# A change to a kernel

A Trainium2 kernel in Tile for eight cores. Each change is traced through the code before it is run; then its result is given, and at the end why.

## The inputs

From the reference program:

~~~python
kernel_name = 'mk_adaln_d1_jaxref_r8_b30915'
~~~

The reference program's inputs, by name, type and shape, before any split over the cores:

~~~text
L0_attn_x: bfloat16 [4, 256, 256]
L0_attn_Wq: bfloat16 [256, 2048]
L0_attn_Wk: bfloat16 [256, 512]
L0_attn_Wv: bfloat16 [256, 512]
L0_attn_Wo: bfloat16 [2048, 256]
L0_ffn_gate_w: bfloat16 [16, 256]
L0_ffn_sgate_w: bfloat16 [1, 256]
L0_ffn_w13: bfloat16 [16, 352, 256]
L0_ffn_w2: bfloat16 [16, 256, 176]
L0_ffn_shared_gate_up_w: bfloat16 [1408, 256]
L0_ffn_shared_down_w: bfloat16 [256, 704]
L0_c: bfloat16 [4, 256]
L0_wmod: bfloat16 [256, 1536]
~~~

## The kernel

This version passes the check below.

~~~python
import ml_dtypes
import numpy as np
from concourse import mybir, bass
from concourse.libnrt import PhysicalAddress, get_dma_mask_from_physical, logical_to_physical_core_id
BF = mybir.dt.bfloat16
F = mybir.dt.float32
ALU = mybir.AluOpType
ACT = mybir.ActivationFunctionType
AX = mybir.AxisListType
PSUM = bass.MemoryType.PSUM
POOL = mybir.EngineType.Pool
def input_shard_spec():
    b = ("core_a", "core_b")
    return {
        "L0_attn_x": (b, None, None),
        "L0_c": (b, None),
        "L0_attn_Wq": (None, "hbm"),
        "L0_attn_Wk": (None, "hbm"),
        "L0_attn_Wv": (None, "hbm"),
        "L0_attn_Wo": ("hbm", None),
        "L0_ffn_w13": ("hbm", None, None),
        "L0_ffn_w2": ("hbm", None, None),
        "L0_ffn_shared_down_w": (None, "hbm"),
    }
def _peer(arm, rank):
    lg = arm.logical - arm.logical % 8 + rank
    ph = logical_to_physical_core_id(lg, arm.node_id_4 & 1, trn_type="TRN2")
    return PhysicalAddress.from_phys(ph), get_dma_mask_from_physical(arm.pa.phys, ph)
PE, DVE, SPE, ACTE = mybir.EngineType.PE, mybir.EngineType.DVE, mybir.EngineType.SP, mybir.EngineType.Activation
def _peer_mask(arm, r):
    base = arm.logical - arm.logical % 8
    src = logical_to_physical_core_id(base + r, arm.node_id_4 & 1, trn_type="TRN2")
    dst = logical_to_physical_core_id(base, arm.node_id_4 & 1, trn_type="TRN2")
    return get_dma_mask_from_physical(src, dst)
def _consts():
    d, s = 128, 256
    inv = 1.0 / (10000.0 ** (np.arange(0, d, 2, dtype=np.float32) / d))
    fr = np.arange(s, dtype=np.float32)[:, None] * inv[None, :]
    emb = np.concatenate([fr, fr], axis=1).T
    ident = np.eye(128)
    mask = np.where(np.arange(128)[None, :] > np.arange(128)[:, None], -1e30, 0.0)
    r = d ** -0.25
    tab = np.concatenate([ident, mask, np.cos(emb) * r, np.sin(emb) * r], axis=1)
    sel = np.zeros((2, 17, 256), np.float32)
    for par in range(2):
        for p in range(128):
            sel[par, par * 8 + p // 16, p] = 1.0
        sel[par, 16, 128:] = 1.0
    return tab.astype(ml_dtypes.bfloat16), sel.astype(ml_dtypes.bfloat16)
ORDER_A = """
Kp00.P Kp10.P Km00.V Qp01.P Km10.V Ka00.G Qp10.P Qm01.V Qp00.P Ka10.G Qc10.A Vp.P Qx10.G Qm00.V
Sp010.P Ve.A Kp01.P Qm10.V Sp000.P Km01.V Sm010.V Qp11.P Ka01.G Kp11.P Sm000.V Qc11.A G1.P Se010.A
Km11.V Qx11.V Sp102.P Ka11.G Qm11.V Se000.A Sp100.P Rc01.V Sm102.V Sp112.P Dg01.G Sm100.V Se102.A Sp110.P
Rc00.V Sm112.V Dg00.G Pp010.P Se100.A Sm110.V
"""
ORDER_B = """
m2.V Pe010.A c1301.V gTp.P Se112.A g2.V Pp000.P Rc10.V g3.V Dg10.V Op01.P Pe000.A c1310.G g4.V
gTe.V c1300.V g5a.P Oe01.A Op00.P g5e.V c1311.V Pp101.P Se110.A g5b.P Pe101.V Oe00.A Rc11.V gBe.V
Pp100.P Dg11.G psi.A Wp0.P Pe100.V c20.V Pp110.P c21.A We0.V Op10.P Pe110.V snd0.G xp0.V Pp111.P
Oe10.A Pe111.A x10.V Op11.P st0.V tp08.P Oe11.A ag0.V ve0.V te08.V pw0.G Wp1.P xn0.V mT01.P
We1.V mT00.P hb0.A xp1.V snd1.G ha0.A tp04.P gu006.P te04.A Rp0.P gu010.P rmx0.V x11.V si006.A
gu002.P rd0.V st1.V si010.A rth0.A mu006.V gu008.P si002.A ag1.V rdn0.V ve1.V tp00.P rdr0.V rcs0.V
pw1.G mu002.V si008.A ree0.V gu000.P rlg0.V mu008.V te00.A xn1.V gu012.P rmr0.V res0.V rne0.V rrc0.V
mu010.V si000.A mT10.P si012.A mT11.P rcf0.V mu000.V gu004.P ha1.A hb1.V mu012.V cTp0.P gu106.P si004.A
cTe0.V mu004.V cBp0.P gu100.P si106.A cBe0.V mu106.V tp12.P co004.G si100.A co011.V Rp1.P gu102.P te12.A
rmx1.V co000.V gu104.P rd1.V si102.A mu100.V co008.G rth1.A dn0000.P mu102.V si104.A dn0001.P rdn1.V rlg1.V
dn0040.P rdr1.V mu104.V dn0041.P ree1.V rmr1.V dn0080.P res1.V rne1.V dn0081.P rrc1.V rcs1.V dn0110.P rcf1.V
dn0111.P yt00.V cTp1.P gu112.P yt01.V cTe1.A yy00.V yy01.V cBp1.P gu108.P si112.A cBe1.V sn20.G mu112.V
gu110.P co104.G si108.A co100.V mu108.V si110.A dn1000.P dn1001.P mu110.V dn1040.P co108.V dn1041.P co111.V dn1081.P
dn1080.P dn1111.P wt2.G dn1110.P yt11.V yt10.V yy11.V yy10.V ad00.V ad01.V sn21.G ad10.V ad11.V
"""
def kernel(tc, ins, outs):
    with tc.manual_schedule(engines={PE, DVE, SPE, ACTE, POOL}):
        _body(tc, ins, outs)
def _body(tc, ins, outs):
    nc = tc.nc
    V, S, G, T, SP = nc.vector, nc.scalar, nc.gpsimd, nc.tensor, nc.sync
    tab_np, sel_np = _consts()
    tab_d = nc.inline_tensor(tab_np, name="ctab")
    sel_d = nc.inline_tensor(sel_np, name="csel")
    out = outs[0]
    with tc.tile_pool(name="w", bufs=1) as wp, \
         tc.tile_pool(name="k", bufs=2) as kp, \
         tc.tile_pool(name="ps", bufs=1, space=PSUM) as pp:
        BUFS = {"a": 4, "t": 1, "o": 2, "m": 1}
        def ps(shape, dt=F, tag="a"):
            return pp.tile(shape, dt, name="ps_" + tag, tag=tag, bufs=BUFS[tag])
        def sb(shape, dt, name):
            return wp.tile(shape, dt, name=name)
        warm = sb([128, 512], BF, "warm")
        V.memset(warm[:], 0.0)
        c_sb = sb([128, 2], BF, "c_sb")
        with nc.allow_non_contiguous_dma(reason="256 values, hidden on partitions"):
            S.dma_start(out=c_sb[:], in_=ins["L0_c"][0].rearrange("(k p) -> p k", p=128))
        x_sb = sb([128, 2, 256], BF, "x_sb")
        SP.dma_start(out=x_sb[:], in_=ins["L0_attn_x"][0].rearrange("(n p) d -> p n d", p=128))
        im = sb([128, 256], BF, "im")
        SP.dma_start(out=im[:], in_=tab_d[:, 0:256])
        mhalf = sb([128, 1], F, "mhalf")
        G.memset(mhalf[:], -0.5)
        pre = sb([128, 1], F, "pre")
        S.activation(pre[:], mhalf[:], ACT.Tanh)
        wm_d = ins["L0_wmod"][:, :].rearrange("(k p) n -> p k n", p=128)
        wm = sb([128, 2, 1536], BF, "wm")
        SP.dma_start(out=wm[:, :, 0:512], in_=wm_d[:, :, 0:512])
        tk = sb([128, 2, 2, 256], BF, "tk")
        S.dma_start(out=tk[:, 0], in_=tab_d[:, 256:768].rearrange("p (c t) -> p c t", c=2))
        wk, wv, wq = sb([128, 2, 256], BF, "wk"), sb([128, 2, 256], BF, "wv"), sb([128, 2, 1024], BF, "wq")
        SP.dma_start(out=wk[:], in_=ins["L0_attn_Wk"][:, :].rearrange("(k p) n -> p k n", p=128))
        wq_d = ins["L0_attn_Wq"][:, :].rearrange("(k p) n -> p k n", p=128)
        SP.dma_start(out=wq[:, :, 0:512], in_=wq_d[:, :, 0:512])
        SP.dma_start(out=wq[:, :, 512:1024], in_=wq_d[:, :, 512:1024])
        SP.dma_start(out=wv[:], in_=ins["L0_attn_Wv"][:, :].rearrange("(k p) n -> p k n", p=128))
        SP.dma_start(out=wm[:, :, 512:1536], in_=wm_d[:, :, 512:1536])
        gate_sb = sb([17, 256], BF, "gate_sb")
        SP.dma_start(out=gate_sb[0:16, :], in_=ins["L0_ffn_gate_w"][:, :])
        SP.dma_start(out=gate_sb[16:17, :], in_=ins["L0_ffn_sgate_w"][:, :])
        wo = sb([128, 8, 256], BF, "wo")
        SP.dma_start(out=wo[:], in_=ins["L0_attn_Wo"][:, :].rearrange("(h p) n -> p h n", p=128))
        par = SP.partition_id() % 2
        sel = sb([17, 256], BF, "sel")
        SP.dma_start(out=sel[:], in_=sel_d[bass.ds(par, 1), :, :].rearrange("o e p -> (o e) p"))
        sguT = sb([128, 2, 2, 352], BF, "sguT")
        sgu_d = ins["L0_ffn_shared_gate_up_w"]
        for gu in range(2):
            SP.dma_start_transpose(out=sguT[:, :, gu, :], in_=sgu_d[bass.ds(par * 352 + gu * 704, 352), :])
        w13T = sb([128, 2, 2816], BF, "w13T")
        SP.dma_start_transpose(out=w13T[:], in_=ins["L0_ffn_w13"][:, :, :].flatten_outer_dims())
        w2n = sb([128, 8, 2, 176], BF, "w2n")
        sdn = sb([128, 2, 352], BF, "sdn")
        SP.dma_start(out=w2n[:], in_=ins["L0_ffn_w2"][:, :, :].rearrange("e (p n) i -> p e n i", n=2))
        SP.dma_start(out=sdn[:], in_=ins["L0_ffn_shared_down_w"][:, :].rearrange("(p n) i -> p n i", n=2))
        ident = im[:, 0:128]
        mask = im[:, 128:256]
        pw_ = ps([128, 512], F, "o")
        for _ in range(9):
            T.matmul(pw_[:], lhsT=warm[:, 0:128], rhs=warm[:], start=True, stop=True)
        sgn = sb([128, 2], F, "sgn")
        G.memset(sgn[0:64, 0:1], -1.0)
        G.memset(sgn[64:128, 0:1], 1.0)
        G.memset(sgn[0:64, 1:2], 1.0)
        G.memset(sgn[64:128, 1:2], -1.0)
        recv1 = [sb([128, 256], BF, f"recv1_{t}") for t in range(2)]
        recv2 = [[sb([128, 8, 128], BF, f"recv2_{t}{hf}") for hf in range(2)] for t in range(2)]
        for hf in range(2):
            V.memset(recv2[0][hf][:], 0.0)
            G.memset(recv2[1][hf][:], 0.0)
        def ln_stats(src, name, f1=None, f2=None):
            st = sb([128, 6], F, name + "st")
            V.bn_stats(st[:], src)
            if f1:
                f1()
            mv = sb([128, 2], F, name + "mv")
            V.bn_aggr(mv[:], st[:])
            if f2:
                f2()
            ve = sb([128, 1], F, name + "ve")
            V.tensor_scalar(ve[:], mv[:, 1:2], 1e-5, None, ALU.add)
            rs = sb([128, 1], F, name + "rs")
            G.tensor_tensor(rs[:], ve[:], mhalf[:], ALU.pow)
            return mv, rs
        def ln_norm(dst, src, mr):
            V.tensor_scalar(dst, src, mr[0][:, 0:1], mr[1][:], ALU.subtract, ALU.mult)
        th = sb([128, 2], F, "th")
        S.activation(th[:], c_sb[:], ACT.Tanh, scale=0.5)
        ch = sb([128, 2], F, "ch")
        identf = sb([128, 128], F, "identf")
        xh = [sb([128, 256], F, f"xh{t}") for t in range(2)]
        sc2 = sb([128, 2], F, "sc2")
        scb = sb([128, 2, 2], BF, "scb")
        mr0 = ln_stats(x_sb[:, 0, :], "l10")
        V.tensor_scalar(ch[:], c_sb[:], 0.5, None, ALU.mult)
        V.scalar_tensor_tensor(sc2[:], th[:], 1.0, ch[:], ALU.add, ALU.mult)
        mr1 = ln_stats(x_sb[:, 1, :], "l11", lambda: V.tensor_copy(scb[:, 0, :], sc2[:]),
                       lambda: V.tensor_tensor(scb[:, 1, :], sc2[:], scb[:, 0, :], ALU.subtract))
        V.tensor_copy(identf[:], ident)
        ln_norm(xh[0][:], x_sb[:, 0, :], mr0)
        S.activation(tk[:, 1, 0, :], tk[:, 0, 1, :], ACT.Copy, scale=sgn[:, 0:1])
        G.tensor_scalar(tk[:, 1, 1, :], tk[:, 0, 0, :], sgn[:, 1:2], None, ALU.mult)
        sel4 = sb([4, 4, 128], F, "sel4")
        G.tensor_copy(sel4[:], ident[0:4, 0:4].unsqueeze(2).to_broadcast([4, 4, 128]))
        kz = [(k, z) for k in range(2) for z in range(2)]
        def modcols(bases, tag):
            p = ps([128, len(bases)], F, tag)
            for j, b in enumerate(bases):
                for k, z in kz:
                    T.matmul(p[:, j:j + 1], lhsT=wm[:, k, b:b + 128], rhs=scb[:, z, k:k + 1], start=(k + z == 0), stop=(k + z == 2))
            return p
        def shift_scale(p, name):
            m = sb([128, 4], F, name)
            V.tensor_copy(m[:, 0:2], p[:, 0:2])
            V.tensor_scalar(m[:, 2:4], p[:, 2:4], 1.0, None, ALU.add)
            return m
        m1p = modcols([0, 128, 256, 384], "m")
        hT = sb([128, 2, 256], BF, "hT")
        xT = {}
        def xpose(t):
            for k in range(2):
                p = xT[t, k] = ps([128, 128], F, "a")
                T.transpose(p[:], xh[t][:, k * 128:(k + 1) * 128], identf[:])
        xpose(0)
        m1 = shift_scale(m1p, "mod1")
        ln_norm(xh[1][:], x_sb[:, 1, :], mr1)
        xpose(1)
        for t in range(2):
            V.tensor_scalar(hT[:, 0, t * 128:(t + 1) * 128], xT[t, 0][:], m1[:, 2:3], m1[:, 0:1], ALU.mult, ALU.add)
            S.activation(hT[:, 1, t * 128:(t + 1) * 128], xT[t, 1][:], ACT.Identity, bias=m1[:, 1:2], scale=m1[:, 3:4])
        steps = {}
        def step(name):
            def reg(f):
                steps[name] = f
                return f
            return reg
        def copy(e, o, i):
            (S.copy if e is S else e.tensor_copy)(o, i)
        L = {}
        kk = [sb([128, 2, 256], BF, f"kk{h}") for h in range(2)]
        v_sb = sb([128, 2, 256], BF, "v_sb")
        oT = sb([128, 2, 8, 128], BF, "oT")
        tab_k = tk[:].rearrange("p u c t -> p c u t")
        part = [sb([128, 256], BF, f"part{t}") for t in range(2)]
        xp = [sb([128, 256], F, f"xp{t}") for t in range(2)]
        x1 = [sb([128, 256], F, f"x1_{t}") for t in range(2)]
        h2T = sb([128, 2, 256], BF, "h2T")
        y = [[sb([128, 128], BF, f"y{t}{hf}") for hf in range(2)] for t in range(2)]
        mm = [sb([128, 14, 128], BF, f"mm{t}") for t in range(2)]
        hh_ = [sb([128, 14, 128], BF, f"hh{t}") for t in range(2)]
        gB = sb([128, 4, 128], F, "gB")
        gq = sb([128, 4, 4], F, "gq")
        gateT = sb([128, 2, 17], BF, "gateT")
        w13P = sb([128, 2, 2, 1408], BF, "w13P")
        w2c = sb([128, 2, 1408], BF, "w2c")
        w2T = sb([128, 14, 256], BF, "w2T")
        def tok(t):
            return slice(t * 128, (t + 1) * 128)
        def def_k(h, t):
            @step(f"Kp{h}{t}")
            def _(e):
                p = L["K", h, t] = ps([128, 2, 128], F, "a")
                for k in range(2):
                    T.matmul(p[:, 0, :], lhsT=wk[:, k, h * 128:(h + 1) * 128], rhs=hT[:, k, tok(t)], start=(k == 0), stop=(k == 1))
                for k in range(2):
                    for half in range(2):
                        T.matmul(p[half * 64:(half + 1) * 64, 1, :], lhsT=wk[:, k, h * 128 + (1 - half) * 64: h * 128 + (2 - half) * 64], rhs=hT[:, k, tok(t)], start=(k == 0), stop=(k == 1), tile_position=(0, half * 64))
            @step(f"Km{h}{t}")
            def _(e):
                tmp = L["Kt", h, t] = sb([128, 2, 2, 128], F, f"ktmp{h}{t}")
                V.tensor_tensor(tmp[:], L["K", h, t][:].unsqueeze(1).to_broadcast([128, 2, 2, 128]), tab_k[:, :, :, tok(t)], ALU.mult)
            @step(f"Ka{h}{t}")
            def _(e):
                tmp = L["Kt", h, t]
                e.tensor_tensor(kk[h][:, :, tok(t)], tmp[:, :, 0, :], tmp[:, :, 1, :], ALU.add)
        def def_q(t, g):
            a = sb([128, 4, 2, 128], BF, f"ab{t}{g}")
            L["ab", t, g] = a
            @step(f"Qp{t}{g}")
            def _(e):
                p = L["Q", t, g] = ps([128, 4, 128], F, "a")
                for i in range(4):
                    h = g * 4 + i
                    for k in range(2):
                        T.matmul(p[:, i, :], lhsT=wq[:, k, h * 128:(h + 1) * 128], rhs=hT[:, k, tok(t)], start=(k == 0), stop=(k == 1))
            def qmul(e, i0, i1, src):
                n = i1 - i0
                e.tensor_tensor(a[:, i0:i1], src.unsqueeze(2).to_broadcast([128, n, 2, 128]),
                                tk[:, 0, :, tok(t)].unsqueeze(1).to_broadcast([128, n, 2, 128]), ALU.mult)
            @step(f"Qm{t}{g}")
            def _(e):
                n = 4 if t == 0 else 2
                qmul(V, 0, n, L["Q", t, g][:, 0:n])
            if t == 1:
                qf = sb([128, 2, 128], F, f"qf{g}")
                @step(f"Qc{t}{g}")
                def _(e):
                    S.copy(qf[:], L["Q", t, g][:, 2:4])
                @step(f"Qx{t}{g}")
                def _(e):
                    qmul(e, 2, 4, qf[:])
        def def_s(t, g):
            w = 128 * (t + 1)
            n = 4 // (t + 1)
            pr, nm, ss = sb([128, 4, w], BF, f"pr{t}{g}"), sb([128, 4], F, f"nm{t}{g}"), sb([128, 4], F, f"ss{t}{g}")
            d = sb([128, 4, 128], BF, f"dg{t}{g}")
            rc = sb([128, 4], BF, f"rc{t}{g}")
            pts = [sb([128, 4, 128], BF, f"pts{t}{g}{kb}") for kb in range(t + 1)]
            def half(h0):
                @step(f"Sp{t}{g}{h0}")
                def _(e):
                    p = L["S", t, g, h0] = ps([128, n, w], F, "a")
                    for i in range(n):
                        for ci in range(2):
                            T.matmul(p[:, i, :], lhsT=L["ab", t, g][:, h0 + i, ci, :], rhs=kk[g][:, ci, 0:w], start=(ci == 0), stop=False)
                        T.matmul(p[:, i, t * 128:w], lhsT=ident, rhs=mask, start=False, stop=True)
                @step(f"Sm{t}{g}{h0}")
                def _(e):
                    V.tensor_reduce(nm[:, h0:h0 + n], L["S", t, g, h0][:], AX.X, ALU.max, negate=True)
                @step(f"Se{t}{g}{h0}")
                def _(e):
                    for i in range(n):
                        h = h0 + i
                        S.activation(pr[:, h, :], L["S", t, g, h0][:, i, :], ACT.Exp, bias=nm[:, h:h + 1], scale=1.0, accum_out=ss[:, h:h + 1])
            for h0 in range(0, 4, n):
                half(h0)
            @step(f"Rc{t}{g}")
            def _(e):
                with nc.allow_low_precision(reason="probabilities are bf16"):
                    V.reciprocal(rc[:], ss[:])
            @step(f"Dg{t}{g}")
            def _(e):
                e.tensor_tensor(d[:], ident.unsqueeze(1).to_broadcast([128, 4, 128]), rc[:].unsqueeze(2).to_broadcast([128, 4, 128]), ALU.mult)
            def ptr(kb):
                @step(f"Pp{t}{g}{kb}")
                def _(e):
                    p = L["P", t, g, kb] = ps([128, 4, 128], F, "t")
                    for h in range(4):
                        T.matmul(p[:, h, :], lhsT=pr[:, h, kb * 128:(kb + 1) * 128], rhs=d[:, h, :], start=True, stop=True)
                @step(f"Pe{t}{g}{kb}")
                def _(e):
                    copy(e, pts[kb][:], L["P", t, g, kb][:])
            for kb in range(t + 1):
                ptr(kb)
            @step(f"Op{t}{g}")
            def _(e):
                p = L["O", t, g] = ps([128, 4, 128], F, "o")
                for kb in range(t + 1):
                    T.matmul(p[:], lhsT=v_sb[:, kb, g * 128:(g + 1) * 128], rhs=pts[kb][:], start=(kb == 0), stop=(kb == t))
            @step(f"Oe{t}{g}")
            def _(e):
                copy(e, oT[:, t, g * 4:(g + 1) * 4, :], L["O", t, g][:])
        @step("Vp")
        def _(e):
            p = L["V"] = ps([128, 2, 256], F, "o")
            for t in range(2):
                for k in range(2):
                    T.matmul(p[:, t, :], lhsT=hT[:, k, tok(t)], rhs=wv[:, k, :], start=(k == 0), stop=(k == 1))
        @step("Ve")
        def _(e):
            copy(e, v_sb[:], L["V"][:])
        @step("G1")
        def _(e):
            L["G1"] = modcols([768, 896, 1024, 1152, 512, 640, 1280, 1408], "m")
        @step("m2")
        def _(e):
            L["m2"] = shift_scale(L["G1"], "mod2")
            V.tensor_copy(gq[:, 0], L["G1"][:, 4:8])
        @step("g2")
        def _(e):
            V.tensor_scalar(gq[:, 1], gq[:, 0], 0.0, 0.5, ALU.is_ge, ALU.subtract)
            V.tensor_scalar(gq[:, 2], gq[:, 0], -0.25, 0.25, ALU.max, ALU.min)
        @step("g3")
        def _(e):
            V.scalar_tensor_tensor(gq[:, 1], gq[:, 1], 0.5, gq[:, 0], ALU.mult, ALU.add)
        @step("g4")
        def _(e):
            V.tensor_tensor(gq[:, 3], gq[:, 1], gq[:, 2], ALU.subtract)
        @step("g5a")
        def _(e):
            p = L["g5"] = ps([4, 128], F, "m")
            T.transpose(p[:], gq[:, 3], identf[:])
        @step("g5e")
        def _(e):
            L["gr"] = sb([4, 128], F, "grow")
            copy(e, L["gr"][:], L["g5"][:])
        @step("g5b")
        def _(e):
            p = L["g5b"] = ps([128, 4, 128], F, "m")
            for j in range(4):
                T.matmul(p[:, j, :], lhsT=sel4[:, j, :], rhs=L["gr"][:], start=True, stop=True)
        @step("gBe")
        def _(e):
            copy(e, gB[:], L["g5b"][:])
        @step("gTp")
        def _(e):
            p = L["gT"] = ps([128, 2, 32], BF, "m")
            for k in range(2):
                T.transpose(p[:, k, 0:17], gate_sb[:, k * 128:(k + 1) * 128], ident[0:17, 0:17])
        @step("gTe")
        def _(e):
            V.tensor_copy(gateT[:], L["gT"][:, :, 0:17])
        def def_c13(k, gu):
            @step(f"c13{k}{gu}")
            def _(e):
                copy(e, w13P[:, k, gu, :].rearrange("p (e i) -> p e i", e=8),
                     w13T[:, k, :].rearrange("p (e g i) -> p e g i", e=8, g=2)[:, :, gu, :])
        def def_c2(n):
            @step(f"c2{n}")
            def _(e):
                copy(e, w2c[:, n, :].rearrange("p (e i) -> p e i", e=8), w2n[:, :, n, :])
        def def_w2t(j0):
            n = min(4, 14 - j0)
            @step(f"tp{j0:02d}")
            def _(e):
                p = L["w2", j0] = ps([128, 4, 256], BF, "t")
                for jj in range(n):
                    j = j0 + jj
                    for hh in range(2):
                        if j < 11:
                            T.transpose(p[:, jj, hh * 128:(hh + 1) * 128], w2c[:, hh, j::11], ident)
                        else:
                            c0, c1 = (j - 11) * 128, min(352, (j - 10) * 128)
                            T.transpose(p[0:c1 - c0, jj, hh * 128:(hh + 1) * 128], sdn[:, hh, c0:c1], ident)
            @step(f"te{j0:02d}")
            def _(e):
                p = L["w2", j0]
                if j0 + n < 14:
                    copy(e, w2T[:, j0:j0 + n, :], p[:, 0:n, :])
                else:
                    copy(e, w2T[:, j0:j0 + 1, :], p[:, 0:1, :])
                    copy(e, w2T[0:96, j0 + 1:j0 + 2, :], p[0:96, 1:2, :])
        def def_mid(t, cc):
            @step(f"Wp{t}")
            def _(e):
                p = L["W", t] = ps([128, 256], F, "o")
                for h in range(8):
                    T.matmul(p[:], lhsT=oT[:, t, h, :], rhs=wo[:, h, :], start=(h == 0), stop=(h == 7))
            @step(f"We{t}")
            def _(e):
                V.tensor_tensor(part[t][:], L["W", t][:], gB[:, 0:2].rearrange("p a b -> p (a b)"), ALU.mult)
            @step(f"xp{t}")
            def _(e):
                e.tensor_tensor(xp[t][:], part[t][:], x_sb[:, t, :], ALU.add)
            @step(f"snd{t}")
            def _(e):
                cc = L["cc"]
                for arm in tc.SwitchCoreId([POOL], n=256):
                    pa, m = _peer(arm, (arm.logical % 8) ^ 1)
                    L["pm"] = bin(m).count("1")
                    cc.remote_dma(recv1[t][:], part[t][:], remote_sem=cc.sems[t], pid=pa.pnc, routing_id=pa.rid, dma_engine_mask=m)
                cc.wait_inc(cc.sems[t], L["pm"], acquire=[recv1[t][:]])
            @step(f"x1{t}")
            def _(e):
                V.tensor_tensor(x1[t][:], xp[t][:], recv1[t][:], ALU.add)
            st, mv, ve, rs = (sb([128, n], F, f"l2{a}{t}") for a, n in (("st", 6), ("mv", 2), ("ve", 1), ("rs", 1)))
            xh2 = sb([128, 256], F, f"xh2{t}")
            @step(f"st{t}")
            def _(e):
                V.bn_stats(st[:], x1[t][:])
            @step(f"ag{t}")
            def _(e):
                V.bn_aggr(mv[:], st[:])
            @step(f"ve{t}")
            def _(e):
                V.tensor_scalar(ve[:], mv[:, 1:2], 1e-5, None, ALU.add)
            @step(f"pw{t}")
            def _(e):
                G.tensor_tensor(rs[:], ve[:], mhalf[:], ALU.pow)
            @step(f"xn{t}")
            def _(e):
                ln_norm(xh2[:], x1[t][:], (mv, rs))
            def mt(k):
                @step(f"mT{t}{k}")
                def _(e):
                    p = L["mT", t, k] = ps([128, 128], F, "mt"[k])
                    T.transpose(p[:], xh2[:, k * 128:(k + 1) * 128], identf[:])
            mt(0)
            mt(1)
            def hev(k):
                @step(f"h{'ab'[k]}{t}")
                def _(e):
                    m2 = L["m2"]
                    if e is S:
                        S.activation(h2T[:, k, tok(t)], L["mT", t, k][:], ACT.Identity, bias=m2[:, k:k + 1], scale=m2[:, 2 + k:3 + k])
                    else:
                        V.tensor_scalar(h2T[:, k, tok(t)], L["mT", t, k][:], m2[:, 2 + k:3 + k], m2[:, k:k + 1], ALU.mult, ALU.add)
            hev(0)
            hev(1)
        def def_router(t):
            m8, nh, tq, e_ = sb([128, 8], F, f"m8{t}"), sb([128, 1], F, f"nh{t}"), sb([128, 16], F, f"tq{t}"), sb([128, 16], F, f"re{t}")
            lg, rep, sg_, es, dn = sb([128, 16], F, f"rl{t}"), sb([128, 16], F, f"rr{t}"), sb([128, 1], F, f"rsg{t}"), sb([128, 1], F, f"res{t}"), sb([128, 16], F, f"rdn{t}")
            cf = sb([128, 17], BF, f"cf{t}")
            cT = sb([17, 128], BF, f"cT{t}")
            cB = L["cB", t] = sb([128, 2, 128], BF, f"cB{t}")
            @step(f"Rp{t}")
            def _(e):
                p = L["R", t] = ps([128, 17], F, "m")
                for k in range(2):
                    T.matmul(p[:], lhsT=h2T[:, k, tok(t)], rhs=gateT[:, k, :], start=(k == 0), stop=(k == 1))
            @step(f"rmx{t}")
            def _(e):
                V.max(m8[:], L["R", t][:, 0:16])
            @step(f"rd{t}")
            def _(e):
                V.tensor_scalar(nh[:], m8[:, 0:1], -0.5, None, ALU.mult)
            @step(f"rth{t}")
            def _(e):
                S.activation(tq[:], L["R", t][:, 0:16], ACT.Tanh, bias=nh[:], scale=0.5)
                S.activation(sg_[:], L["R", t][:, 16:17], ACT.Tanh, scale=0.5)
            @step(f"rlg{t}")
            def _(e):
                V.tensor_copy(lg[:], L["R", t][:, 0:16])
                V.memset(m8[:, 4:8], 3.0e38)
            @step(f"rmr{t}")
            def _(e):
                V.match_replace(rep[:], m8[:], lg[:], -3.0e38)
            @step(f"rne{t}")
            def _(e):
                V.tensor_tensor(rep[:], rep[:], lg[:], ALU.not_equal)
            @step(f"rdn{t}")
            def _(e):
                V.tensor_scalar(dn[:], tq[:], -1.0, 1.0, ALU.mult, ALU.add)
            @step(f"rdr{t}")
            def _(e):
                V.reciprocal(dn[:], dn[:])
            @step(f"ree{t}")
            def _(e):
                V.scalar_tensor_tensor(e_[:], tq[:], 1.0, dn[:], ALU.add, ALU.mult)
            @step(f"res{t}")
            def _(e):
                V.tensor_reduce(es[:], e_[:], AX.X, ALU.add)
            @step(f"rrc{t}")
            def _(e):
                V.reciprocal(es[:], es[:])
            @step(f"rcs{t}")
            def _(e):
                V.tensor_scalar(cf[:, 16:17], sg_[:], 0.5, 0.5, ALU.mult, ALU.add)
            @step(f"rcf{t}")
            def _(e):
                V.scalar_tensor_tensor(cf[:, 0:16], e_[:], es[:], rep[:], ALU.mult, ALU.mult)
            @step(f"cTp{t}")
            def _(e):
                p = L["cT", t] = ps([17, 128], BF, "m")
                T.transpose(p[:], cf[:], ident)
            @step(f"cTe{t}")
            def _(e):
                copy(e, cT[:], L["cT", t][:])
            @step(f"cBp{t}")
            def _(e):
                p = L["cBp", t] = ps([128, 2, 128], F, "m")
                for i in range(2):
                    T.matmul(p[:, i, :], lhsT=sel[:, i * 128:(i + 1) * 128], rhs=cT[:], start=True, stop=True)
            @step(f"cBe{t}")
            def _(e):
                copy(e, cB[:], L["cBp", t][:])
        @step("psi")
        def _(e):
            z = sb([128, 1], F, "zsi")
            S.activation(z[:], mhalf[:], ACT.Silu)
        def def_gu(t, j0):
            sg = sb([128, 2, 128], BF, f"sg{t}{j0}")
            parts = [(0, 2, 128)] if j0 + 1 < 13 else [(0, 1, 128), (1, 2, 96)]
            @step(f"gu{t}{j0:02d}")
            def _(e):
                pg = L["gu", t, j0] = ps([128, 2, 2, 128], F, "a")
                for jj in range(2):
                    j = j0 + jj
                    for g_ in range(2):
                        for k in range(2):
                            if j < 11:
                                w_ = w13P[:, k, g_, j::11]
                                o_ = pg[:, g_, jj, :]
                            else:
                                c0, c1 = (j - 11) * 128, min(352, (j - 10) * 128)
                                w_ = sguT[:, k, g_, c0:c1]
                                o_ = pg[0:c1 - c0, g_, jj, :]
                            T.matmul(o_, lhsT=w_, rhs=h2T[:, k, tok(t)], start=(k == 0), stop=(k == 1))
            @step(f"si{t}{j0:02d}")
            def _(e):
                pg = L["gu", t, j0]
                for a, b, r in parts:
                    S.activation(sg[0:r, a:b], pg[0:r, 0, a:b], ACT.Silu)
            @step(f"mu{t}{j0:02d}")
            def _(e):
                pg = L["gu", t, j0]
                for a, b, r in parts:
                    V.tensor_tensor(mm[t][0:r, j0 + a:j0 + b], pg[0:r, 1, a:b], sg[0:r, a:b], ALU.mult)
        def def_down(t, a0, b0):
            @step(f"co{t}{a0:02d}")
            def _(e):
                for a, b in [(a0, b0)] if b0 < 14 else [(11, 13), (13, 14)]:
                    i = 0 if a < 11 else 1
                    r = 96 if a == 13 else 128
                    e.tensor_tensor(hh_[t][0:r, a:b], mm[t][0:r, a:b], L["cB", t][0:r, i:i + 1, :].to_broadcast([r, b - a, 128]), ALU.mult)
            def dn(hf):
                @step(f"dn{t}{a0:02d}{hf}")
                def _(e):
                    if a0 == 0:
                        L["acc", t, hf] = ps([128, 128], F, "o")
                    for j in range(a0, b0):
                        r = 96 if j == 13 else 128
                        T.matmul(L["acc", t, hf][:], lhsT=hh_[t][0:r, j, :], rhs=w2T[0:r, j, :].rearrange("p (n q) -> p q n", n=2)[:, hf * 64:(hf + 1) * 64, :], start=(j == 0), stop=(j == 13))
            for hf in range(2):
                dn(hf)
        def def_fin(t, hf):
            cs = slice(hf * 128, (hf + 1) * 128)
            yt = sb([128, 128], F, f"yt{t}{hf}")
            @step(f"yt{t}{hf}")
            def _(e):
                V.tensor_tensor(yt[:], L["acc", t, hf][:], gB[:, 2 + hf], ALU.mult)
            @step(f"yy{t}{hf}")
            def _(e):
                V.scalar_tensor_tensor(y[t][hf][:], x1[t][:, cs], 0.5, yt[:], ALU.mult, ALU.add)
        def total(arm):
            return sum(bin(_peer_mask(arm, r)).count("1") for r in range(8))
        def def_send2(t):
            @step(f"sn2{t}")
            def _(e):
                cc = L["cc"]
                for arm in tc.SwitchCoreId([POOL], n=256):
                    me = arm.logical % 8
                    pa, m = _peer(arm, 0)
                    for hf in range(2):
                        cc.remote_dma(recv2[t][hf][:, me, :], y[t][hf][:], remote_sem=cc.sems[2 + 2 * t + hf], pid=pa.pnc, routing_id=pa.rid, dma_engine_mask=m)
                    if me == 0 and t == 1:
                        for hf in range(2):
                            cc.wait_inc(cc.sems[4 + hf], total(arm), acquire=[recv2[1][hf][:]])
        @step("wt2")
        def _(e):
            cc = L["cc"]
            for arm in tc.SwitchCoreId([POOL], n=256):
                if arm.logical % 8 == 0:
                    for hf in range(2):
                        cc.wait_inc(cc.sems[2 + hf], total(arm), acquire=[recv2[0][hf][:]])
        def def_store(t):
            o = sb([128, 4, 256], BF, f"o{t}")
            def add(hf):
                @step(f"ad{t}{hf}")
                def _(e):
                    r = recv2[t][hf]
                    V.tensor_tensor(o[:, :, hf * 128:(hf + 1) * 128], r[:, 0::2, :], r[:, 1::2, :], ALU.add)
                    if hf == 1:
                        SP.dma_start(out=out[:, t * 128:(t + 1) * 128, :].rearrange("b p d -> p b d"), in_=o[:])
            add(0)
            add(1)
        for t in range(2):
            for h in range(2):
                def_k(h, t)
                def_q(t, h)
                def_s(t, h)
                def_c13(t, h)
            def_mid(t, None)
            def_router(t)
            for j0 in range(0, 14, 2):
                def_gu(t, j0)
            for a, b in ((0, 4), (4, 8), (8, 11), (11, 14)):
                def_down(t, a, b)
            for hf in range(2):
                def_fin(t, hf)
            def_c2(t)
        for j0 in (0, 4, 8, 12):
            def_w2t(j0)
        for t in range(2):
            def_send2(t)
            def_store(t)
        eng = {"P": T, "V": V, "A": S, "G": G}
        def run(order):
            for w in order.split():
                steps[w[:-2]](eng[w[-1]])
        run(ORDER_A)
        with tc.collective(replica_groups=[list(range(8))], shared_outs=[r[:] for r in recv1 + recv2[0] + recv2[1]], sems=6) as cc:
            L["cc"] = cc
            run(ORDER_B)
~~~

## The check

Each version is built for the chip and then run in the instruction-level simulator with its race detector on. The run must end, and the outputs must be finite and agree with the reference within bounds. A version can fail by a data race, a semaphore race, a deadlock, NaN or inf, wrong values, a read of memory that it has not written, or a refusal by the build. The simulator fills memory that was never written with NaN and refuses most reads of bytes that still belong to an earlier tile. Tile gives a tile its slot at its first write; tiles of one tag take their slots in the order in which the code first writes them, while other ready work may be reordered; a deadlock over slots is found when the kernel is built.

## Change 1, to the kernel above

~~~diff
--- before.py
+++ after.py
@@ -48,26 +48,26 @@
         sel[par, 16, 128:] = 1.0
     return tab.astype(ml_dtypes.bfloat16), sel.astype(ml_dtypes.bfloat16)
 ORDER_A = """
-Kp00.P Kp10.P Km00.V Qp01.P Km10.V Ka00.G Qp10.P Qm01.V Qp00.P Ka10.G Qc10.A Vp.P Qx10.G Qm00.V
-Sp010.P Ve.A Kp01.P Qm10.V Sp000.P Km01.V Sm010.V Qp11.P Ka01.G Kp11.P Sm000.V Qc11.A G1.P Se010.A
-Km11.V Qx11.V Sp102.P Ka11.G Qm11.V Se000.A Sp100.P Rc01.V Sm102.V Sp112.P Dg01.G Sm100.V Se102.A Sp110.P
-Rc00.V Sm112.V Dg00.G Pp010.P Se100.A Sm110.V
+Kp00.P Qp00.P Km00.V Kp01.P Qm00.V Ka00.G Kp10.P Kc01.A Qp01.P Kx01.G Km10.V Kp11.P Sp000.P Qm01.V
+Ka10.G G1.P Sm000.V Ka01.G Qp11.P Km11.V Sp010.P Se000.A Qm11.V Ka11.G Vp.P Qp10.P Ve.A Rc00.V
+Sm010.V Sp110.P Dg00.G Qc10.A m2.V Se010.A Qm10.V Sp112.P Qx10.G Sm110.V Sp100.P Sm112.V Se110.A Pp000.P
+Rc01.V Sp102.P Sm100.V Dg01.G Se112.A Pe000.V gTp.P Sm102.V Se100.A Op00.P c1311.G Pp010.P gTe.V Rc11.V
+g2.V Dg11.V Pe010.A Oe00.A g3.V c1310.V Op01.P
 """
 ORDER_B = """
-m2.V Pe010.A c1301.V gTp.P Se112.A g2.V Pp000.P Rc10.V g3.V Dg10.V Op01.P Pe000.A c1310.G g4.V
-gTe.V c1300.V g5a.P Oe01.A Op00.P g5e.V c1311.V Pp101.P Se110.A g5b.P Pe101.V Oe00.A Rc11.V gBe.V
-Pp100.P Dg11.G psi.A Wp0.P Pe100.V c20.V Pp110.P c21.A We0.V Op10.P Pe110.V snd0.G xp0.V Pp111.P
-Oe10.A Pe111.A x10.V Op11.P st0.V tp08.P Oe11.A ag0.V ve0.V te08.V pw0.G Wp1.P xn0.V mT01.P
-We1.V mT00.P hb0.A xp1.V snd1.G ha0.A tp04.P gu006.P te04.A Rp0.P gu010.P rmx0.V x11.V si006.A
-gu002.P rd0.V st1.V si010.A rth0.A mu006.V gu008.P si002.A ag1.V rdn0.V ve1.V tp00.P rdr0.V rcs0.V
-pw1.G mu002.V si008.A ree0.V gu000.P rlg0.V mu008.V te00.A xn1.V gu012.P rmr0.V res0.V rne0.V rrc0.V
-mu010.V si000.A mT10.P si012.A mT11.P rcf0.V mu000.V gu004.P ha1.A hb1.V mu012.V cTp0.P gu106.P si004.A
-cTe0.V mu004.V cBp0.P gu100.P si106.A cBe0.V mu106.V tp12.P co004.G si100.A co011.V Rp1.P gu102.P te12.A
-rmx1.V co000.V gu104.P rd1.V si102.A mu100.V co008.G rth1.A dn0000.P mu102.V si104.A dn0001.P rdn1.V rlg1.V
-dn0040.P rdr1.V mu104.V dn0041.P ree1.V rmr1.V dn0080.P res1.V rne1.V dn0081.P rrc1.V rcs1.V dn0110.P rcf1.V
-dn0111.P yt00.V cTp1.P gu112.P yt01.V cTe1.A yy00.V yy01.V cBp1.P gu108.P si112.A cBe1.V sn20.G mu112.V
-gu110.P co104.G si108.A co100.V mu108.V si110.A dn1000.P dn1001.P mu110.V dn1040.P co108.V dn1041.P co111.V dn1081.P
-dn1080.P dn1111.P wt2.G dn1110.P yt11.V yt10.V yy11.V yy10.V ad00.V ad01.V sn21.G ad10.V ad11.V
+Pp111.P Se102.A g4.V Oe01.V g4h.V c1300.G c1301.V Wp0.P psi.A g4l.V Rc10.V Pe111.V Dg10.V c21.G
+g5a.P Pp110.P g5e.A c20.V g5b.P Pe110.V gBe.A Pp101.P We0.V Op11.P Pe101.A xp0.V snd0.G Oe11.A
+Pp100.P Pe100.A x10.V Op10.P st0.V tp04.P Oe10.A ag0.V ve0.V te04.A pw0.G Wp1.P xn0.V mT00.P
+We1.V mT01.P ha0.A xp1.V snd1.G hb0.A Rp0.P gu008.P rmx0.V rd0.V gu004.P rth0.A si008.A x11.V
+tp00.P rdn0.V si004.A rlg0.V rdr0.V rmr0.V gu002.P rcs0.V ree0.V te00.A rne0.V res0.V st1.V gu010.P
+rrc0.V ag1.V rcf0.V ve1.V si002.A mu004.V cTp0.P pw1.G tp08.P si010.A mu008.V cTe0.A gu012.P mu002.V
+te08.A xn1.V cBp0.P mu010.V gu006.P cBe0.A si012.A mT11.P co008.G si006.A mT10.P mu012.V hb1.A gu000.P
+ha1.V co011.V Rp1.P si000.A gu108.P rmx1.V mu006.V gu104.P rd1.V co004.V si108.A rth1.A mu000.V gu102.P
+si104.A mu108.V gu106.P co000.V si102.A rdn1.V rlg1.V rdr1.V dn0000.P rmr1.V si106.A rcs1.V dn0001.P ree1.V
+rne1.V res1.V dn0040.P mu102.V dn0041.P rrc1.V mu104.V dn0080.P rcf1.V dn0081.P mu106.V dn0110.P cTp1.P dn0111.P
+yt00.V cTe1.A gu100.P yy00.V yt01.V cBp1.P gu110.P si100.A yy01.V cBe1.A sn20.G mu100.V gu112.P si110.A
+co104.G co100.V mu110.V si112.A dn1000.P co108.V dn1001.P dn1040.P mu112.V dn1041.P co111.V dn1080.P dn1081.P dn1110.P
+dn1111.P wt2.G yt10.V yt11.V yy10.V yy11.V ad00.V sn21.G ad01.V ad10.V ad11.V
 """
 def kernel(tc, ins, outs):
     with tc.manual_schedule(engines={PE, DVE, SPE, ACTE, POOL}):
@@ -95,7 +95,6 @@
         x_sb = sb([128, 2, 256], BF, "x_sb")
         SP.dma_start(out=x_sb[:], in_=ins["L0_attn_x"][0].rearrange("(n p) d -> p n d", p=128))
         im = sb([128, 256], BF, "im")
-        SP.dma_start(out=im[:], in_=tab_d[:, 0:256])
         mhalf = sb([128, 1], F, "mhalf")
         G.memset(mhalf[:], -0.5)
         pre = sb([128, 1], F, "pre")
@@ -103,6 +102,7 @@
         wm_d = ins["L0_wmod"][:, :].rearrange("(k p) n -> p k n", p=128)
         wm = sb([128, 2, 1536], BF, "wm")
         SP.dma_start(out=wm[:, :, 0:512], in_=wm_d[:, :, 0:512])
+        S.dma_start(out=im[:], in_=tab_d[:, 0:256])
         tk = sb([128, 2, 2, 256], BF, "tk")
         S.dma_start(out=tk[:, 0], in_=tab_d[:, 256:768].rearrange("p (c t) -> p c t", c=2))
         wk, wv, wq = sb([128, 2, 256], BF, "wk"), sb([128, 2, 256], BF, "wv"), sb([128, 2, 1024], BF, "wq")
@@ -124,12 +124,14 @@
         sgu_d = ins["L0_ffn_shared_gate_up_w"]
         for gu in range(2):
             SP.dma_start_transpose(out=sguT[:, :, gu, :], in_=sgu_d[bass.ds(par * 352 + gu * 704, 352), :])
+        w2T = sb([128, 14, 256], BF, "w2T")
+        sd = ins["L0_ffn_shared_down_w"]
+        SP.dma_start_transpose(out=w2T[:, 11:13, :], in_=sd[:, 0:256])
+        SP.dma_start_transpose(out=w2T[0:96, 13, :], in_=sd[:, 256:352])
         w13T = sb([128, 2, 2816], BF, "w13T")
         SP.dma_start_transpose(out=w13T[:], in_=ins["L0_ffn_w13"][:, :, :].flatten_outer_dims())
         w2n = sb([128, 8, 2, 176], BF, "w2n")
-        sdn = sb([128, 2, 352], BF, "sdn")
         SP.dma_start(out=w2n[:], in_=ins["L0_ffn_w2"][:, :, :].rearrange("e (p n) i -> p e n i", n=2))
-        SP.dma_start(out=sdn[:], in_=ins["L0_ffn_shared_down_w"][:, :].rearrange("(p n) i -> p n i", n=2))
         ident = im[:, 0:128]
         mask = im[:, 128:256]
         pw_ = ps([128, 512], F, "o")
@@ -168,28 +170,26 @@
         xh = [sb([128, 256], F, f"xh{t}") for t in range(2)]
         sc2 = sb([128, 2], F, "sc2")
         scb = sb([128, 2, 2], BF, "scb")
-        mr0 = ln_stats(x_sb[:, 0, :], "l10")
-        V.tensor_scalar(ch[:], c_sb[:], 0.5, None, ALU.mult)
-        V.scalar_tensor_tensor(sc2[:], th[:], 1.0, ch[:], ALU.add, ALU.mult)
-        mr1 = ln_stats(x_sb[:, 1, :], "l11", lambda: V.tensor_copy(scb[:, 0, :], sc2[:]),
-                       lambda: V.tensor_tensor(scb[:, 1, :], sc2[:], scb[:, 0, :], ALU.subtract))
-        V.tensor_copy(identf[:], ident)
+        mr0 = ln_stats(x_sb[:, 0, :], "l10", lambda: V.tensor_scalar(ch[:], c_sb[:], 0.5, None, ALU.mult),
+                       lambda: V.scalar_tensor_tensor(sc2[:], th[:], 1.0, ch[:], ALU.add, ALU.mult))
+        V.tensor_copy(scb[:, :, 0], sc2[:])
+        mr1 = ln_stats(x_sb[:, 1, :], "l11", lambda: V.tensor_tensor(scb[:, :, 1], sc2[:], scb[:, :, 0], ALU.subtract),
+                       lambda: V.tensor_copy(identf[:], ident))
         ln_norm(xh[0][:], x_sb[:, 0, :], mr0)
         S.activation(tk[:, 1, 0, :], tk[:, 0, 1, :], ACT.Copy, scale=sgn[:, 0:1])
         G.tensor_scalar(tk[:, 1, 1, :], tk[:, 0, 0, :], sgn[:, 1:2], None, ALU.mult)
-        sel4 = sb([4, 4, 128], F, "sel4")
-        G.tensor_copy(sel4[:], ident[0:4, 0:4].unsqueeze(2).to_broadcast([4, 4, 128]))
-        kz = [(k, z) for k in range(2) for z in range(2)]
+        sel8 = sb([8, 4, 128], BF, "sel8")
+        G.tensor_tensor(sel8[:], ident[0:8, 0:4].unsqueeze(2).to_broadcast([8, 4, 128]), ident[0:8, 4:8].unsqueeze(2).to_broadcast([8, 4, 128]), ALU.add)
         def modcols(bases, tag):
-            p = ps([128, len(bases)], F, tag)
+            p = ps([128, len(bases), 2], F, tag)
             for j, b in enumerate(bases):
-                for k, z in kz:
-                    T.matmul(p[:, j:j + 1], lhsT=wm[:, k, b:b + 128], rhs=scb[:, z, k:k + 1], start=(k + z == 0), stop=(k + z == 2))
+                for k in range(2):
+                    T.matmul(p[:, j, :], lhsT=wm[:, k, b:b + 128], rhs=scb[:, k, :], start=(k == 0), stop=(k == 1))
             return p
-        def shift_scale(p, name):
-            m = sb([128, 4], F, name)
-            V.tensor_copy(m[:, 0:2], p[:, 0:2])
-            V.tensor_scalar(m[:, 2:4], p[:, 2:4], 1.0, None, ALU.add)
+        def shift_scale(p, name, n):
+            m = sb([128, n], F, name)
+            V.tensor_reduce(m[:], p[:], AX.X, ALU.add)
+            V.tensor_scalar(m[:, 2:4], m[:, 2:4], 1.0, None, ALU.add)
             return m
         m1p = modcols([0, 128, 256, 384], "m")
         hT = sb([128, 2, 256], BF, "hT")
@@ -199,7 +199,7 @@
                 p = xT[t, k] = ps([128, 128], F, "a")
                 T.transpose(p[:], xh[t][:, k * 128:(k + 1) * 128], identf[:])
         xpose(0)
-        m1 = shift_scale(m1p, "mod1")
+        m1 = shift_scale(m1p, "mod1", 4)
         ln_norm(xh[1][:], x_sb[:, 1, :], mr1)
         xpose(1)
         for t in range(2):
@@ -227,10 +227,10 @@
         hh_ = [sb([128, 14, 128], BF, f"hh{t}") for t in range(2)]
         gB = sb([128, 4, 128], F, "gB")
         gq = sb([128, 4, 4], F, "gq")
+        ghl = sb([128, 2, 4], BF, "ghl")
         gateT = sb([128, 2, 17], BF, "gateT")
         w13P = sb([128, 2, 2, 1408], BF, "w13P")
         w2c = sb([128, 2, 1408], BF, "w2c")
-        w2T = sb([128, 14, 256], BF, "w2T")
         def tok(t):
             return slice(t * 128, (t + 1) * 128)
         def def_k(h, t):
@@ -242,10 +242,20 @@
                 for k in range(2):
                     for half in range(2):
                         T.matmul(p[half * 64:(half + 1) * 64, 1, :], lhsT=wk[:, k, h * 128 + (1 - half) * 64: h * 128 + (2 - half) * 64], rhs=hT[:, k, tok(t)], start=(k == 0), stop=(k == 1), tile_position=(0, half * 64))
+            tmp = L["Kt", h, t] = sb([128, 2, 2, 128], F, f"ktmp{h}{t}")
+            def kmul(e, src):
+                e.tensor_tensor(tmp[:], src.unsqueeze(1).to_broadcast([128, 2, 2, 128]), tab_k[:, :, :, tok(t)], ALU.mult)
             @step(f"Km{h}{t}")
             def _(e):
-                tmp = L["Kt", h, t] = sb([128, 2, 2, 128], F, f"ktmp{h}{t}")
-                V.tensor_tensor(tmp[:], L["K", h, t][:].unsqueeze(1).to_broadcast([128, 2, 2, 128]), tab_k[:, :, :, tok(t)], ALU.mult)
+                kmul(V, L["K", h, t][:])
+            if t == 1:
+                kf = sb([128, 2, 128], F, f"kf{h}")
+                @step(f"Kc{h}{t}")
+                def _(e):
+                    S.copy(kf[:], L["K", h, t][:])
+                @step(f"Kx{h}{t}")
+                def _(e):
+                    kmul(e, kf[:])
             @step(f"Ka{h}{t}")
             def _(e):
                 tmp = L["Kt", h, t]
@@ -341,31 +351,37 @@
             L["G1"] = modcols([768, 896, 1024, 1152, 512, 640, 1280, 1408], "m")
         @step("m2")
         def _(e):
-            L["m2"] = shift_scale(L["G1"], "mod2")
-            V.tensor_copy(gq[:, 0], L["G1"][:, 4:8])
+            L["m2"] = shift_scale(L["G1"], "mod2", 8)
         @step("g2")
         def _(e):
-            V.tensor_scalar(gq[:, 1], gq[:, 0], 0.0, 0.5, ALU.is_ge, ALU.subtract)
-            V.tensor_scalar(gq[:, 2], gq[:, 0], -0.25, 0.25, ALU.max, ALU.min)
+            g = L["m2"][:, 4:8]
+            V.tensor_scalar(gq[:, 1], g, 0.0, 0.5, ALU.is_ge, ALU.subtract)
+            V.tensor_scalar(gq[:, 2], g, -0.25, 0.25, ALU.max, ALU.min)
         @step("g3")
         def _(e):
-            V.scalar_tensor_tensor(gq[:, 1], gq[:, 1], 0.5, gq[:, 0], ALU.mult, ALU.add)
+            V.scalar_tensor_tensor(gq[:, 1], gq[:, 1], 0.5, L["m2"][:, 4:8], ALU.mult, ALU.add)
         @step("g4")
         def _(e):
             V.tensor_tensor(gq[:, 3], gq[:, 1], gq[:, 2], ALU.subtract)
+        @step("g4h")
+        def _(e):
+            V.tensor_copy(ghl[:, 0], gq[:, 3])
+        @step("g4l")
+        def _(e):
+            V.tensor_tensor(ghl[:, 1], gq[:, 3], ghl[:, 0], ALU.subtract)
         @step("g5a")
         def _(e):
-            p = L["g5"] = ps([4, 128], F, "m")
-            T.transpose(p[:], gq[:, 3], identf[:])
+            p = L["g5"] = ps([8, 128], BF, "m")
+            T.transpose(p[:], ghl[:].rearrange("p a b -> p (a b)"), ident)
         @step("g5e")
         def _(e):
-            L["gr"] = sb([4, 128], F, "grow")
+            L["gr"] = sb([8, 128], BF, "grow")
             copy(e, L["gr"][:], L["g5"][:])
         @step("g5b")
         def _(e):
             p = L["g5b"] = ps([128, 4, 128], F, "m")
             for j in range(4):
-                T.matmul(p[:, j, :], lhsT=sel4[:, j, :], rhs=L["gr"][:], start=True, stop=True)
+                T.matmul(p[:, j, :], lhsT=sel8[:, j, :], rhs=L["gr"][:], start=True, stop=True)
         @step("gBe")
         def _(e):
             copy(e, gB[:], L["g5b"][:])
@@ -387,26 +403,16 @@
             def _(e):
                 copy(e, w2c[:, n, :].rearrange("p (e i) -> p e i", e=8), w2n[:, :, n, :])
         def def_w2t(j0):
-            n = min(4, 14 - j0)
+            n = min(4, 11 - j0)
             @step(f"tp{j0:02d}")
             def _(e):
                 p = L["w2", j0] = ps([128, 4, 256], BF, "t")
                 for jj in range(n):
-                    j = j0 + jj
                     for hh in range(2):
-                        if j < 11:
-                            T.transpose(p[:, jj, hh * 128:(hh + 1) * 128], w2c[:, hh, j::11], ident)
-                        else:
-                            c0, c1 = (j - 11) * 128, min(352, (j - 10) * 128)
-                            T.transpose(p[0:c1 - c0, jj, hh * 128:(hh + 1) * 128], sdn[:, hh, c0:c1], ident)
+                        T.transpose(p[:, jj, hh * 128:(hh + 1) * 128], w2c[:, hh, j0 + jj::11], ident)
             @step(f"te{j0:02d}")
             def _(e):
-                p = L["w2", j0]
-                if j0 + n < 14:
-                    copy(e, w2T[:, j0:j0 + n, :], p[:, 0:n, :])
-                else:
-                    copy(e, w2T[:, j0:j0 + 1, :], p[:, 0:1, :])
-                    copy(e, w2T[0:96, j0 + 1:j0 + 2, :], p[0:96, 1:2, :])
+                copy(e, w2T[:, j0:j0 + n, :], L["w2", j0][:, 0:n, :])
         def def_mid(t, cc):
             @step(f"Wp{t}")
             def _(e):
@@ -577,7 +583,7 @@
                         L["acc", t, hf] = ps([128, 128], F, "o")
                     for j in range(a0, b0):
                         r = 96 if j == 13 else 128
-                        T.matmul(L["acc", t, hf][:], lhsT=hh_[t][0:r, j, :], rhs=w2T[0:r, j, :].rearrange("p (n q) -> p q n", n=2)[:, hf * 64:(hf + 1) * 64, :], start=(j == 0), stop=(j == 13))
+                        T.matmul(L["acc", t, hf][:], lhsT=hh_[t][0:r, j, :], rhs=w2T[:, j, :].rearrange("p (n q) -> p q n", n=2)[:, hf * 64:(hf + 1) * 64, :] if j < 11 else w2T[0:r, j, hf * 128:(hf + 1) * 128], start=(j == 0), stop=(j == 13))
             for hf in range(2):
                 dn(hf)
         def def_fin(t, hf):
@@ -636,7 +642,7 @@
             for hf in range(2):
                 def_fin(t, hf)
             def_c2(t)
-        for j0 in (0, 4, 8, 12):
+        for j0 in (0, 4, 8):
             def_w2t(j0)
         for t in range(2):
             def_send2(t)
~~~

### Trace

1. Hunks in order.
 - ORDER_A and ORDER_B are rewritten: most steps' places and some engines change; new names are `Kc01`, `Kx01`, `g4h`, `g4l`.
 - The `im` load moves from the SP queue to the ACT queue.
 - `w2T` is declared early; two SP transposing DMAs fill rows 11 to 13 of it; `sdn` goes.
 - `scb` becomes [p, k, z]; `sel4` (F) becomes `sel8` (BF); `modcols` writes [128, n, 2]; `shift_scale` reduces over the last dim.
 - `def_k` gains a path through `kf`.
 - `g2`/`g3` read `m2[:, 4:8]`; `ghl` holds a high and a low bf16 part; `g5a` transposes 8 rows in BF.
 - `def_w2t` covers j 0 to 10 only; `dn` reads j ≥ 11 without the interleave.

2. Load of `im`. `S.dma_start(out=im[:], ...)` comes before the first reads, `identf` and `sel8`. Tile generates the wait from the recorded write, whichever queue issues it.

3. modcols. `scb[:, :, 0]` takes the rounded `sc2`, and `scb[:, :, 1]` takes `sc2` minus that. For j = 0, k = 0 starts and k = 1 stops over `p[:, 0, :]`, with rhs [128, 2]; the last j is 7. Each group closes before the next opens, so clearing the bank's bits by the next `start` loses nothing: the Trainium skill (PSUM page) says the bits are cleared, not the data. The reduce then sums hi and lo. For `mod2`, columns 0:2 are shift, 2:4 scale plus 1, and 4:8 the gates. The width is 16 fp32, within one bank. The numbers are the same as before.

4. Gate broadcast. `ghl` rows a*4+b give 8 rows. `sel8` at row r, column j is ident[r, j] + ident[r, 4+j], so it is 1 for r = j and r = j+4: hi plus lo. The transpose output is BF into a BF tile of 128 even, contiguous elements, and `gr` is BF. The values agree to about 16 bits. ORDER_B runs g4, g4h, g4l, g5a, g5e, g5b, gBe in that order. This closes.

5. Shared down weights. `sd[:, 0:256]` is [256, 256]; its transpose fills `w2T[:, 11:13, :]`, 128 × 2 × 256. The second takes 96 columns into `w2T[0:96, 13, :]`. Column d is now in natural order, and `dn` reads `hf*128:(hf+1)*128` for j ≥ 11. For j < 11, position hh*128+q is d = 2q+hh, and the `p q n` view gives natural order too. The transposes go out on the one SP queue that already issues the others, so there is one stream. `te08` copies n = 3 rows, 8 to 10, disjoint from 11 to 13. This closes.

6. K path. `Kp01` writes K[0,1], `Kc01.A` copies it to `kf` in SBUF, `Kx01.G` multiplies from `kf` (GpSimd, SBUF only), and `Ka01.G` follows. For h=1, t=1, `Km11.V` then `Ka11.G`. For t=0, `Km00` and `Km10`. All four `ktmp` are written before their `Ka`.

7. Slots of "a" (4). K00, Q00; Km00 frees K00; K01; Qm00 frees Q00; K10; Kc01 frees K01; Q01; Km10 frees K10; K11; S000: three live. Qm01 frees Q01; Q11 enters; Km11 frees K11; S010; Se000 frees S000; Q10: at most three or four. Sp110, Sp112, Sp100, Sp102 follow with Se010, Qm10 and Se110 between them. No allocation waits on a step listed later. "m": G1, m2 frees; gTp, gTe frees; then g5a. "t": Pp000/Pe000, Pp010/Pe010, Pp111/Pe111, and so on, alternating. "o": V, O00, O01, W0, each evacuated in time. No cycle is seen.

8. Q path, asked as in step 6: who writes each head of `ab` before `Sp` reads it? `def_q` has no hunk, so `n = 4 if t == 0 else 2` and `qmul(V, 0, n, ...)` stand. For t=0, Qm00 and Qm01 write heads 0 to 3. For t=1, g=0, Qm10 writes heads 0:2, and `Qc10.A` with `Qx10.G` writes heads 2:4. But Qx10 follows `Sp112.P` in the list and precedes `Sp102.P`, which is the reader of those heads: in order.

9. For t=1, g=1, `Qm11.V` writes heads 0:2. Heads 2:4 are written only by `qmul(e, 2, 4, qf[:])` in step `Qx11`, fed by `Qc11`. The old ORDER_A held `Qc11.A` and `Qx11.V`; the diff removes them. Searching the new ORDER_A finds `Qp11.P` and `Qm11.V`, and of the `Qc` and `Qx` steps only `Qc10.A` and `Qx10.G`. ORDER_B begins at `Pp111.P` and holds no Q step. `run` calls only the listed names, so `Qx11` is never executed.

10. The consequence: `Sp112` runs h0 = 2, i = 0 and 1, with `lhsT=L["ab", t, g][:, h0 + i, ci, :]`, that is ab11 heads 2 and 3. That tile is `sb([128, 4, 2, 128], BF, "ab11")`, its own name in a bufs=1 pool, so no other tile's write fills those 2 × 256 elements. The tile exists, since Qm11 wrote part of it, but these bytes were never written. The simulator's fill there is NaN, so scores, softmax and heads 6 and 7 of `oT` would follow as NaN were the read let through.

11. Weighing. The rest of the rewrite holds: layouts, slots and DMA order close. The fault of step 9 lies on every schedule, since it is an omitted producer and not an ordering. It should be met at the first matmul of `Sp112`, as a read of memory never written; NaN is the same event seen further on.

Verdict before the run: it reads memory that it has not written, or goes out of bounds (chance of passing: 4 in 100).

### Result

The version read memory that it had not written, or went out of bounds.

~~~text
concourse.bass_interp.WorkerFailure: Worker process crashed during simulation: 1 (exit code 1), 2 (exit code 1), 3 (exit code 1), 4 (exit code 1), 5 (exit code 1), 6 (exit code 1), 7 (exit code 1), 8 (exit code 1)
Worker 1 raised RuntimeError: Attempt to read data for sbuf tensor ab11_313 (id: 128) accessed memory that's uninitialized
(The other workers' errors are in this exception's `raised`, and on stderr.)
~~~

## Trying a fix

Step 9 of the trace found it: `ab11_313` is `ab11`, whose heads 2:4 only `Qx11` writes, from the `qf` that `Qc11` fills, and the new `ORDER_A` lists neither. The repair lists both after `Qp11.P` and before `Sp112.P`; `Qc11.A` also comes before `Qp10.P` takes its slot.

~~~diff
--- before.py
+++ after.py
@@ -50,5 +50,5 @@
 ORDER_A = """
 Kp00.P Qp00.P Km00.V Kp01.P Qm00.V Ka00.G Kp10.P Kc01.A Qp01.P Kx01.G Km10.V Kp11.P Sp000.P Qm01.V
-Ka10.G G1.P Sm000.V Ka01.G Qp11.P Km11.V Sp010.P Se000.A Qm11.V Ka11.G Vp.P Qp10.P Ve.A Rc00.V
+Ka10.G G1.P Sm000.V Ka01.G Qp11.P Km11.V Sp010.P Se000.A Qm11.V Qc11.A Ka11.G Qx11.G Vp.P Qp10.P Ve.A Rc00.V
 Sm010.V Sp110.P Dg00.G Qc10.A m2.V Se010.A Qm10.V Sp112.P Qx10.G Sm110.V Sp100.P Sm112.V Se110.A Pp000.P
 Rc01.V Sp102.P Sm100.V Dg01.G Se112.A Pe000.V gTp.P Sm102.V Se100.A Op00.P c1311.G Pp010.P gTe.V Rc11.V
~~~

`Qm11` writes heads 0:2 and `Qx11` heads 2:4, so `Sp112` reads a complete `ab11`. `Qx11` reads only SBUF, as GpSimd must. Of tag "a", `Q11` and `S010` are live when `Qp10` takes a slot, so four suffice. A count of the other step names in both orders finds none missing. The main risk is a second fault that the early crash hid, in the new transposes into `w2T` or the bf16 gate broadcast. Chance of passing: 88 in 100.

The patched version passed the check.

The run confirms that listing `Qc11.A` and `Qx11.G` cures the fault, and the rest of change 1 agrees within the check's bounds in this order; it was not run on a chip. Nothing of the change is given up. The forecast's "`Q11` and `S010` are live" miscounts by list order: `Qm11.V` and `Qc11.A` both precede `Qp10.P`, so of the two only `S010` is live. Of the other old names the new orders also drop `Km01`, `tp12` and `te12`: `Kc01` and `Kx01` replace the first, and the change removes the steps of the other two, so no other needed step is missing.

## Why change 1 failed

The rule, from the check, is that a version can fail by a read of memory that it has not written, as the matmul of `Sp112` does here. Before the change `Qx11.V` stood in `ORDER_A` ahead of `Sp112.P` and filled heads 2 and 3. A chip would be harmed too (not run): by the code nothing computes those two heads, so the matmul would use leftover SBUF contents and give wrong attention.

The trace in hindsight. The verdict before the run was right. Step 9 decided it by searching both orders for a writer of heads 2:4; steps 8 and 10 supplied the split and the reader.

Step 7 is short where it says of "t": "Pp000/Pe000, Pp010/Pe010, Pp111/Pe111, and so on, alternating". The tag also holds the `tp` tiles and, by `"mt"[k]`, `mT01` and `mT11`: `tp04`/`te04`, `mT01`/`hb0`, `tp00`/`te00`, `tp08`/`te08` and `mT11`/`hb1` share its one slot. They alternate too, so no cycle follows from the omission.

Step 3 is too strong where it says "The numbers are the same as before": the same products are now summed in another order, so they agree only up to fp32 rounding.

Step 7's count for "a" was given only in part ("three or four"), and step 5 took the transposed layout of `w2T` without a stated rule. The failing version reached the simulator, so no deadlock over slots was found in it. The patched version keeps that layout and its outputs agree within the bounds, which the first run could not show.

To carry over. When a hand-written order of steps is replaced, compare the old and new sets of names: for each name dropped, find which part of a tile it alone wrote, and whether a remaining step still reads that part.
